# A change to a kernel

A Trainium2 kernel in raw Bass. Each change is traced through the code before it is run; then its result is given, and at the end why.

## The inputs

From the reference program:

~~~python
kernel_name = 'mk_seq_preln_d1_jaxref_r4_e9fa6a'
~~~

The reference program's inputs, by name, type and shape:

~~~text
L0_attn_x: float32 [2, 2048, 256]
L0_attn_Wq: float32 [256, 256]
L0_attn_bq: float32 [256]
L0_attn_Wk: float32 [256, 256]
L0_attn_bk: float32 [256]
L0_attn_Wv: float32 [256, 256]
L0_attn_bv: float32 [256]
L0_attn_Wo: float32 [256, 256]
L0_attn_bo: float32 [256]
L0_ffn_rW1: float32 [256, 512]
L0_ffn_rb1: float32 [512]
L0_ffn_rW2: float32 [512, 4]
L0_ffn_rb2: float32 [4]
L0_ffn_We1: float32 [4, 256, 1024]
L0_ffn_be1: float32 [4, 1024]
L0_ffn_We2: float32 [4, 1024, 256]
L0_ffn_be2: float32 [4, 256]
~~~

## The kernel

This version passes the check below. Parts that the changes do not touch are left out, as marked.

~~~python
from contextlib import ExitStack
import numpy as np
import concourse.bass as bass
from concourse import mybir
F32 = mybir.dt.float32
F32R = mybir.dt.float32r
BF16 = mybir.dt.bfloat16
ALU = mybir.AluOpType
ACT = mybir.ActivationFunctionType
AXIS = mybir.AxisListType
I32 = mybir.dt.int32
U32 = mybir.dt.uint32
P = 128
BATCH, SEQ, DIM = 2, 2048, 256
HEADS = 16
HD = DIM // HEADS
TOKENS = BATCH * SEQ
TILES = TOKENS // P
BT = 4
BLOCK = BT * P
BLOCKS = TOKENS // BLOCK
BPS = SEQ // BLOCK
ST = SEQ // P
KD = DIM // P
NHEADS = BATCH * HEADS
EXPERTS, HIDDEN, RHID = 4, 1024, 512
MH = HIDDEN // P
MR = RHID // P
JUMP, LOCAL_STRENGTH, WINDOW, EPS = 0.6, 0.4, 3, 1e-10
# ... lines 30 to 32 left out
STACK = HD * len(Q_ROWS)
SROWS = STACK + PIECES
ROW_TILES = 2
ROW_TILE = P // ROW_TILES
SPLIT = SEQ // ROW_TILES
STACK_ROWS = ROW_TILE + SROWS
STACK_DMAS = 2 * ROW_TILES * len(Q_ROWS)
WIN = P + 2 * WINDOW
BAND = BT * WIN + 2 * WINDOW
LOOK = 21
SHIFT_AT = 12
QUAD = 32
PER_TOKEN = 2
SLOTS = 512
ST_TILES = SLOTS // P
HALF_TILE = SLOTS // 2
REGION = TOKENS
XS_ROWS = EXPERTS * REGION + SLOTS
GATE_AT, ID_AT, ROW = DIM, DIM + EXPERTS, DIM + 8
CHUNK = 512
W_CHUNKS = 2 * DIM * HIDDEN // (P * CHUNK)
STEPS = TOKENS // HALF_TILE
HALF_TILES = PER_TOKEN * TOKENS // HALF_TILE + EXPERTS - 1
EARLY = PER_TOKEN * SEQ // SLOTS - EXPERTS + 1
SINGLES = EXPERTS + (HALF_TILES - EXPERTS) % 2
LATE = (HALF_TILES - SINGLES) // 2 - EARLY
PAIRS = EARLY + LATE
MOE_TILES = PAIRS + SINGLES
TILE_COL = list(range(EARLY))
for single in range(SINGLES):
    TILE_COL += range(EARLY + single * LATE // SINGLES, EARLY + (single + 1) * LATE // SINGLES)
    TILE_COL.append(PAIRS + single)
TILE_BT = [BT if col < PAIRS else BT // 2 for col in TILE_COL]
BT_UPTO = [sum(TILE_BT[:n]) for n in range(MOE_TILES + 1)]
def ds(start, size):
    return bass.ds(start, size)
def twice(engine, pairs, body):
    with engine.Fori(0, pairs - 1) as i:
        body(i, False)
    body(pairs - 1, True)
def wait_apart(engine, count, sem, value, held, held_value):
    if isinstance(value, int):
        engine.wait_ge(sem, value)
    else:
        engine.reg_mov(count, value)
        engine.wait_ge(held, held_value)
        engine.wait_ge(sem, count)
def load_stack(sp, dram, which, rows, stack, n, split, signal):
    for h in range(ROW_TILES):
        toks = slice(h * SPLIT, (h + 1) * SPLIT) if split else slice(0, SEQ)
        for j, c in enumerate(rows):
            row = h * ROW_TILE + j * HD
            sp.dma_start(stack[row:row + HD, :].bitcast(F32),
                         dram["qk_pieces"][which, ds(n, 1), :, c, toks].squeeze(0)).then_inc(signal, 16)
def load_max(sp, dram, q_stack, k_stack, n, signal):
    load_stack(sp, dram, 0, Q_ROWS, q_stack, n, False, signal)
    load_stack(sp, dram, 1, K_ROWS, k_stack, n, True, signal)
def load_score(sp, dram, q_stack, k_stack, n, signal):
    load_stack(sp, dram, 0, Q_ROWS, q_stack, n, True, signal)
    load_stack(sp, dram, 1, K_ROWS, k_stack, n, False, signal)
def mix_heads(nc, keep, out, i, m):
    b, kt = i // BPS, (i % BPS) * BT
    band, o, v = keep["band"], *(keep[n].rearrange("p b t h d -> p b t (h d)")[:, b, :, m * P:(m + 1) * P] for n in "ov")
    for t in range(BT):
        nc.tensor.matmul(out[:, t * P:(t + 1) * P], o[:, kt + t, :], keep["jump"][:], start=t == 0, stop=False)
    for t in range(BT):
        q0, q1 = max(0, t * P - WINDOW), min(BLOCK, (t + 1) * P + WINDOW)
# ... lines 100 to 109 stand in the diff
    def sem(name):
        return ctx.enter_context(nc.semaphore(name))
    x_sb, v_sb, ident, max_q, max_k = (keep[n] for n in ("x", "v", "ident", "max_q0", "max_k0"))
    w = {"q": sb("w_q", [P, KD, DIM]), "k": sb("w_k", [P, KD, DIM]), "v": keep["w_v"]}
    bias_v, xnT = keep["bias_v"], keep["xnT"]
    bias_qk = sb("bias_qk", [P, 2, KD])
    half = sb("half", [P, BT])
    stats = [sb(f"stats{u}", [P, BT, 6]) for u in range(2)]
    mv = [sb(f"mv{u}", [P, BT, 2]) for u in range(2)]
    var = [sb(f"var{u}", [P, BT]) for u in range(2)]
    rstd = [sb(f"rstd{u}", [P, BT]) for u in range(2)]
    xn = [sb(f"xn{u}", [P, BT, DIM]) for u in range(2)]
    pieces = [sb(f"pieces{u}", [P, 2, KD, PIECES, BLOCK], F32R) for u in range(2)]
    psum = keep["psum"]
    ps_t = psum[:, 0:2, :]
    ps_qk = [psum[:, 4 + j, :] for j in range(2 * KD)]
    QK = 2 * KD
    ident_in, weights_in, pool_set = sem("ident_in"), sem("weights_in"), sem("pool_set")
    biases_in = keep["biases_in"]
    x_in = [sem(f"x_in{u}") for u in range(2)]
    stats_done, mv_done, var_ready, rstd_ready = sem("stats_done"), sem("mv_done"), sem("var_ready"), sem("rstd_ready")
    xn_ready, t_ready, xnT_ready = sem("xn_ready"), sem("t_ready"), keep["xnT_ready"]
    qk_ready, piece_hi, piece_lo = sem("qk_ready"), sem("piece_hi"), keep["piece_lo"]
    stored, first_stack = keep["stored"], keep["first_stack"]
    pairs = BLOCKS // 2
    def peeled(engine, body):
        body(0, True, False)
        with engine.Fori(1, pairs - 1) as i:
            body(i, False, False)
        body(pairs - 1, False, True)
    @block.sync
    def _(sp):
        def load_x(n, u):
            sp.dma_start(x_sb[:, ds(n * BT, BT), :],
                         dram["x"].rearrange("(n p) f -> p n f", p=P)[:, ds(n * BT, BT), :]).then_inc(x_in[u], 16)
        def load_w(n, signal):
            sp.dma_start(w[n][:], dram[f"w{n}T"].rearrange("(k p) n -> p k n", p=P)).then_inc(signal, 16)
        load_x(0, 0)
        sp.dma_start(ident[:], dram["ident"]).then_inc(ident_in, 16)
        load_w("q", weights_in)
        load_x(1, 1)
        load_w("k", weights_in)
        for dst, src in ((bias_qk[:, 0, :], dram["bq"]), (bias_qk[:, 1, :], dram["bk"]),
                         (bias_v[:], dram["bv"].rearrange("(o f) -> o f", o=1).partition_broadcast(P)),
                         (keep["jump"][:], dram["jump"])):
            sp.dma_start(dst, src).then_inc(biases_in, 16)
        load_w("v", biases_in)
        with sp.Fori(1, pairs) as i:
            for u in range(2):
                sp.wait_ge(x_in[u], 16 * i)
                load_x(2 * i + u, u)
        for seq in range(BATCH):
            with sp.Fori(seq * BPS // 2, (seq + 1) * BPS // 2) as i:
                for u in range(2):
                    n = 2 * i + u
                    for qk in range(2):
                        for m in range(KD):
                            sp.wait_ge(piece_lo, QK * n + 2 * qk + m + 1)
                            head = seq * HEADS + m * (HEADS // KD)
                            dst = dram["qk_pieces"][qk, head:head + HEADS // KD, :, :, ds((n % BPS) * BLOCK, BLOCK)]
                            sp.dma_start(dst.rearrange("h d c t -> (h d) c t"),
                                         pieces[u][:, qk, m, :, :].bitcast(F32)).then_inc(stored[u], 16)
            for u in range(2):
                sp.wait_ge(stored[u], 16 * QK * (seq + 1) * BPS // 2)
            if seq == 0:
                load_max(sp, dram, max_q, max_k, 0, first_stack)
    @block.gpsimd
    def _(pool):
        nc.gpsimd.memset(half[:], -0.5).then_inc(pool_set, 1)
        nc.gpsimd.memset(v_sb[:, :, 0], 0.0).then_inc(pool_set, 1)
        nc.gpsimd.memset(v_sb[:, :, ST + 1], 0.0).then_inc(pool_set, 1)
# ... lines 181 to 281 left out
def attend(nc, ctx, dram, keep, block):
    def sb(name, shape, dt=F32):
        return ctx.enter_context(nc.sbuf_tensor(name, shape, dt))
    def sem(name):
        return ctx.enter_context(nc.semaphore(name))
    x_sb, v_sb, o_sb, ident = (keep[n] for n in ("x", "v", "o", "ident"))
# ... lines 288 to 292 left out
    w_v, bias_v, xnT = keep["w_v"], keep["bias_v"], keep["xnT"]
    w_r1 = sb("w_r1", [P, KD, RHID])
    bias_o = sb("bias_o", [P, DIM])
    v_ones = [sb(f"v_ones{u}", [P, ST, QUAD]) for u in range(2)]
    probs = [sb(f"probs{c}", [P, SEQ]) for c in range(2)]
    heads_sb = sb("heads_sb", [P, BLOCK])
    heads_tok = sb("heads_tok", [P, BLOCK])
    part_max, neg_max, shift, shift_row = (keep[n] for n in ("part_max", "neg_max", "shift", "shift_row"))
    inv_sum = sb("inv_sum", [P, ST])
    w_raw = sb("w_raw", [P, CHUNK])
    w_pair = sb("w_pair", [P, 2, CHUNK], F32R)
# ... lines 304 to 309 left out
    CH = BPS
    CHUNKS = (0, 2, 1, 3)
# ... lines 312 to 314 left out
    def unit(n, kb, c, ends=False):
        after = (kb > HEADS_AT + 1) + (kb > SHIFT_AT + 1 and not ends)
# ... lines 317 to 321 left out
    def count_of(at):
        return at[0] + at[1] + 1
    def bank_of(at):
        return ps_s[at[1] % RING]
    SHIFT_DMAS = PIECES * ROW_TILES
    PARTS = 2
# ... lines 328 to 334 left out
        keep[n] for n in ("biases_in", "xnT_ready", "piece_lo", "stored", "first_stack"))
# ... lines 336 to 338 left out
    v_in = sem("v_in")
# ... lines 340 to 348 left out
    pairs = NHEADS // 2
# ... lines 350 to 362 left out
    def v_tiles(b, vb):
        return v_sb[:, ds(b // BPS, 1), ds(1 + (b % BPS) * BT + 2 * vb, 2), :, :].squeeze(1)
    @block.sync
    def _(sp):
# ... lines 367 to 376 left out
        for dst, src in ((w_o[:], dram["woT"].rearrange("(k p) n -> p k n", p=P)),
                         (w_r1[:], dram["rW1"].rearrange("(k p) n -> p k n", p=P)),
                         (w_r2[:], dram["rW2"].rearrange("(k p) n -> p k n", p=P)),
                         (b_r1[:], dram["rb1"]),
                         (bias_o[:], dram["bo"].rearrange("(o f) -> o f", o=1).partition_broadcast(P))):
            sp.dma_start(dst, src).then_inc(route_in, 16)
        sp.wait_ge(first_copied, 1)
        load_shift(0)
        sp.dma_start(keep["band"][:], dram["band"][0]).then_inc(keep["band_in"], 16)
        def load_chunk(n):
            sp.dma_start(w_raw[:], dram["we"][ds(n, 1)].squeeze(0)).then_inc(w_in, 16)
        def store_chunk(n):
            sp.wait_ge(w_lo, n + 1)
            sp.dma_start(dram["w_split"][ds(n, 1)].squeeze(0), w_pair[:].bitcast(F32)).then_inc(w_stored, 16)
        def pad_slots(n):
            sp.dma_start(dram["xs"][ds(n * SLOTS, SLOTS), :], dram["pads"]).then_inc(pads_in, 16)
        pad_slots(NHEADS)
        sp.dma_start(dram["out"][TOKENS:, :], dram["pads"][:, 0:DIM]).then_inc(pads_in, 16)
        load_chunk(0)
        def body(i, last):
            for u in range(2):
                n = 2 * i + u
                if not last:
                    sp.wait_ge(m_ready, 2 * ST * (n + 1))
                    load_max(sp, dram, max_q[u], max_k[u], n + 2, max_in[u])
                pad_slots(n)
                store_chunk(n)
                if not (last and u):
                    load_chunk(n + 1)
                if not (last and u):
                    sp.wait_ge(exp_done, count_of(shift_unit(n)))
                    load_shift(1 - u)
                if not last:
                    sp.wait_ge(s_ready, count_of(unit(n, ST - 1, CH - 1)))
                    load_score(sp, dram, score_q[u], score_k[u], n + 2, score_in[u])
        twice(sp, pairs, body)
    @block.gpsimd
    def _(pool):
        for u in range(2):
            pool.wait_ge(stored[u], 16 * QK * BLOCKS // 2)
        pool.wait_ge(biases_in, 16 * 5)
        for u in range(2):
            for h in range(ROW_TILES):
                row = h * ROW_TILE
                nc.gpsimd.memset(score_k[u][row + QUAD:row + SROWS, :].bitcast(F32), 1.0).then_inc(ones_set, 1)
                pool.wait_ge(ones_set, ROW_TILES * u + h + 1)
        for u in range(2):
            nc.gpsimd.memset(v_ones[u][:], 1.0).then_inc(ones_set, 1)
            pool.wait_ge(ones_set, SCORE_ONES + u + 1)
        nc.gpsimd.memset(heads_sb[:], 1.0).then_inc(o_copied, 1)
        pool.wait_ge(o_copied, 1)
        def stage(n, u):
            nc.gpsimd.tensor_copy(v_ones[u][:, :, 0:HD], v_sb[:, n // HEADS, 1:ST + 1, n % HEADS, :]
                                  ).then_inc(v_in, 1)
        def add_bias(b):
            for vb in range(VB):
                pool.wait_ge(v_copied, VB * b + vb + 1)
                nc.gpsimd.tensor_tensor(v_tiles(b, vb), v_tiles(b, vb),
                                        bias_v[:].rearrange("p (o h d) -> p o h d", o=1, d=HD)
                                        .broadcast_to([P, 2, HEADS, HD]), ALU.add).then_inc(v_biased, 1)
        with pool.Fori(0, BPS) as b:
            add_bias(b)
        pool.wait_ge(v_biased, VB * BPS)
        stage(0, 0)
        pool.wait_ge(v_in, 1)
        stage(1, 1)
# ... lines 443 to 448 stand in the diff
        nc.gpsimd.tensor_tensor(w_r1_lo[:], w_r1[:], w_r1_hi[:].bitcast(F32), ALU.subtract).then_inc(route_split, 1)
        pool.wait_ge(route_split, 2)
        nc.gpsimd.tensor_tensor(x_sb[:], x_sb[:], bias_o[:].unsqueeze(1).broadcast_to([P, TILES, DIM]),
                                ALU.add).then_inc(route_split, 1)
        pool.wait_ge(route_split, 3)
        def split_shift(m):
            pool.wait_ge(shift_step, m + 1)
            if m == 1:
                pool.wait_ge(first_tr, 1)
            elif m > 1:
                pool.wait_ge(s_ready, count_of(shift_unit(m - 2)))
            nc.gpsimd.tensor_copy(shift[:, 0, :], neg_max[:]).then_inc(shift_hi, 1)
            pool.wait_ge(shift_hi, m + 1)
            nc.gpsimd.tensor_tensor(shift[:, 1, :], neg_max[:], shift[:, 0, :].bitcast(F32), ALU.subtract
                                    ).then_inc(shift_ready, 1)
        def normalise(n):
            tok = heads_tok[:].rearrange("p (c b e) -> p c b e", c=BT, b=BPS)
            inv = inv_sum[:].rearrange("p (c b) -> p c b", c=BT)
            pool.wait_ge(inv_ready, n + 1)
            out = o_sb[:, (n - 1) // HEADS, :, (n - 1) % HEADS, :] if n > 0 else keep["spare"]
            out = out.rearrange("p (b c) d -> p c b d", c=BT)
            nc.gpsimd.tensor_tensor(out, tok[:, :, :, 0:HD], inv.unsqueeze(3).broadcast_to([P, BT, BPS, HD]),
                                    ALU.mult).then_inc(tok_used, 1)
        def split_chunk(n):
            pool.wait_ge(w_in, 16 * (n + 1))
            pool.wait_ge(w_stored, 16 * (n + 1))
            nc.gpsimd.tensor_copy(w_pair[:, 0, :], w_raw[:]).then_inc(w_hi, 1)
            pool.wait_ge(w_hi, n + 1)
            nc.gpsimd.tensor_tensor(w_pair[:, 1, :], w_raw[:], w_pair[:, 0, :].bitcast(F32), ALU.subtract
                                    ).then_inc(w_lo, 1)
        pool.sem_inc(w_stored, 16)
        for n in range(NHEADS):
            split_chunk(n)
            normalise(n)
            if n + 1 < NHEADS:
                split_shift(n + 1)
            if n + 2 < NHEADS:
# ... lines 486 to 491 stand in the diff
        def maxima(g, t):
            for p in range(2):
                dve.wait_ge(m_ready, 2 * g + p + 1)
                nc.vector.tensor_reduce(part_max[:, t, p:p + 1], ps_m[p].rearrange("q b f -> q (b f)"),
                                        axis=AXIS.X, op=ALU.max).then_inc(m_read, 1)
        def split_shift(m):
            dve.wait_ge(m_read, 2 * ST * (m + 1))
            if not isinstance(m, int) or m > 0:
                dve.wait_ge(shift_ready, m)
            nc.vector.tensor_reduce(neg_max[:], part_max[:], axis=AXIS.X, op=ALU.max, negate=True
                                    ).then_inc(shift_step, 1)
            dve.wait_ge(shift_step, m + 1)
        def invert(n):
            tok = heads_tok[:].rearrange("p (c b e) -> p c b e", c=BT, b=BPS)
            inv = inv_sum[:].rearrange("p (c b) -> p c b", c=BT)
            dve.wait_ge(exp_done, count_of(heads_unit(n)))
            nc.vector.reciprocal(inv, tok[:, :, :, HD]).then_inc(inv_ready, 1)
        for t in range(ST):
            maxima(t, t)
        split_shift(0)
        dve.wait_ge(shift_step, 1)
        nc.vector.tensor_copy(shift[:, 0, :], neg_max[:]).then_inc(shift_hi, 1)
        dve.wait_ge(shift_hi, 1)
        nc.vector.tensor_tensor(shift[:, 1, :], neg_max[:], shift[:, 0, :].bitcast(F32), ALU.subtract
                                ).then_inc(shift_ready, 1)
        for t in range(LOOK - ST):
            maxima(ST + t, t)
        def body(i, last):
            for u in range(2):
                n = 2 * i + u
                for kb in range(ST):
                    ahead = kb + LOOK - ST
                    if not (last and u + ahead // ST > 0):
                        maxima(ST * (n + 1) + ahead, ahead % ST)
                    if kb == HEADS_AT + 1:
                        invert(n)
                    if ahead == ST - 1 and not (last and u):
                        split_shift(n + 1)
        twice(dve, pairs, body)
        dve.wait_ge(last_copied, 1)
        tok = heads_tok[:].rearrange("p (c b e) -> p c b e", c=BT, b=BPS)
        nc.vector.reciprocal(inv_sum[:].rearrange("p (c b) -> p c b", c=BT), tok[:, :, :, HD]).then_inc(inv_ready, 1)
    @block.scalar
    def _(act):
        act.sem_inc(pv_done, PV_OPEN)
        def exp(n, kb, c, ends):
            at, chunk = unit(n, kb, c, ends), CHUNKS[c]
            if c == 0:
                act.wait_ge(pv_done, ST * n + kb - 1 + PV_OPEN)
            act.wait_ge(s_ready, count_of(at))
            nc.scalar.activation(probs[kb % 2][:, chunk * BLOCK:(chunk + 1) * BLOCK], bank_of(at), ACT.Exp,
                                 scale=float(HD) ** -0.5).then_inc(exp_done, 1)
        def copy_shift(at):
            act.wait_ge(s_ready, count_of(at))
            nc.scalar.activation(shift_row[:], bank_of(at)[0:PIECES * ST, 0:P], ACT.Copy).then_inc(exp_done, 1)
        def copy_tok(n):
            if not isinstance(n, int) or n > 0:
                act.wait_ge(tok_used, n)
            act.wait_ge(s_ready, count_of(heads_unit(n)))
            nc.scalar.activation(heads_tok[:], bank_of(heads_unit(n)), ACT.Copy).then_inc(exp_done, 1)
        def copy_o(n):
            act.wait_ge(pv_done, ST * (n + 1) + PV_OPEN)
            nc.scalar.activation(heads_sb[:], ps_o, ACT.Copy).then_inc(o_copied, 1)
        def copy_v(b, vb, bank):
            act.wait_ge(v_ready, VB * b + vb + 1)
            nc.scalar.activation(v_tiles(b, vb), bank.rearrange("p (t h d) -> p t h d", t=2, d=HD), ACT.Copy
# ... lines 558 to 570 left out
        def body(i, last):
            for u in range(2):
                n = 2 * i + u
                ends = last and u == 1
                for kb in range(ST):
                    nxt = (n, kb + 1) if kb < ST - 1 else (n + 1, 0)
                    more = not (ends and kb == ST - 1)
                    for c in range(CH):
                        if more:
                            exp(*nxt, c, ends)
# ... lines 581 to 584 left out
                    if kb == SHIFT_AT and not ends:
# ... lines 586 to 589 left out
        act.wait_ge(tok_used, NHEADS)
        nc.scalar.activation(heads_tok[:], ps_tr, ACT.Copy).then_inc(last_copied, 1)
    @block.tensor
    def _(pe):
        count = pe.alloc_register("attend_count")
        def maxima(g, t, u, p):
            if not isinstance(g, int) or g > 0:
                pe.wait_ge(m_read, 2 * g + p - 1)
            for h in (1, 0):
                rows = slice(h * ROW_TILE, h * ROW_TILE + STACK)
                last = nc.tensor.matmul(ps_m[p][:, h, :], max_q[u][rows, t * P:(t + 1) * P],
                                        max_k[u][rows, p * BLOCK:(p + 1) * BLOCK], start=True, stop=True)
            last.then_inc(m_ready, 1)
        def wait_bank(at):
            if not isinstance(at[0], int) or at[0] + at[1] >= RING:
                pe.wait_ge(exp_done, at[0] + at[1] - RING + 1)
        def scores(n, kb, u, c, ends):
            at = unit(n, kb, c, ends)
            wait_bank(at)
            h, part = CHUNKS[c] // ROW_TILES, CHUNKS[c] % ROW_TILES
            rows = slice(h * ROW_TILE, h * ROW_TILE + SROWS)
            nc.tensor.matmul(bank_of(at), score_k[u][rows, kb * P:(kb + 1) * P],
                             score_q[u][rows, part * BLOCK:(part + 1) * BLOCK], start=True, stop=True
                             ).then_inc(s_ready, 1)
        def values(n, kb, u, part, ends):
            if part == 0:
                pe.wait_ge(exp_done, count_of(unit(n, kb, CH - 1, ends)))
                if kb == 0:
                    pe.wait_ge(o_copied, n + 1)
            at = part * BLOCK // PARTS
            for j in range(BPS):
                last = nc.tensor.matmul(ps_o[QUAD * j:QUAD * (j + 1), at:at + BLOCK // PARTS], v_ones[u][:, kb, :],
                                        probs[kb % 2][:, j * BLOCK + at:j * BLOCK + at + BLOCK // PARTS],
# ... lines 623 to 631 left out
        def project_v(r, t):
# ... lines 633 to 636 left out
            for k in range(KD):
                last = nc.tensor.matmul(ps_v[r][:, t * DIM:(t + 1) * DIM], xnT[:, b, k, toks], w_v[:, k, :],
                                        start=k == 0, stop=k == KD - 1)
            if t == 1:
                last.then_inc(v_ready, 1)
        pe.wait_ge(biases_in, 16 * 5)
        pe.wait_ge(xnT_ready, BLOCKS)
        for vt in range(V_AHEAD):
            project_v(vt // 2, vt % 2)
        pe.wait_ge(piece_lo, QK * BLOCKS)
        pe.wait_ge(first_stack, 16 * STACK_DMAS)
        for t in range(LOOK):
            if t == ST:
                pe.wait_ge(ones_set, POOL_SET)
                pe.wait_ge(max_in[1], 16 * STACK_DMAS)
            for p in range(2):
                half = 2 * t + p
                if half == SHIFT_HALF:
                    pe.wait_ge(shift_ready, 1)
                    transpose_shift(ps_shift).then_inc(first_tr, 1)
                maxima(t, t % ST, t // ST, p)
                if half == FIRST_SCORES:
                    pe.wait_ge(v_copied, BANKS - 1)
                    pe.wait_ge(score_in[0], 16 * STACK_DMAS)
                    pe.wait_ge(shift_in[0], 16 * SHIFT_DMAS)
                if half >= FIRST_SCORES:
                    scores(0, 0, 0, half - FIRST_SCORES, False)
                for vt in range(v_tiles_before(half), v_tiles_before(half + 1)):
                    project_v(vt // 2, vt % 2)
        pe.wait_ge(v_copied, BANKS)
        def body(i, last):
            for u in range(2):
                n = 2 * i + u
                ends = last and u == 1
                pe.wait_ge(v_in, n + 1)
                for kb in range(ST):
                    ahead = kb + LOOK - ST
                    g, mu = ST * (n + 1) + ahead, (u + 1 + ahead // ST) % 2
                    more_maxima = not (last and u + ahead // ST > 0)
                    more_scores = not (last and u == 1 and kb == ST - 1)
                    nxt = (n, kb + 1, u) if kb < ST - 1 else (n + 1, 0, 1 - u)
                    if ahead == ST and more_maxima:
                        pe.wait_ge(max_in[mu], 16 * STACK_DMAS * (i + 1 + u))
                    if kb == ST - 1 and more_scores:
                        pe.wait_ge(score_in[1 - u], 16 * STACK_DMAS * (i + 1 + u))
                        pe.wait_ge(shift_in[1 - u], 16 * SHIFT_DMAS * (i + 1 + u))
                    if more_scores:
                        scores(*nxt, 0, ends)
                    if more_maxima:
                        maxima(g, ahead % ST, mu, 0)
                    if more_scores:
                        scores(*nxt, 1, ends)
                    values(n, kb, u, 0, ends)
                    if more_scores:
                        scores(*nxt, 2, ends)
                    if more_maxima:
                        maxima(g, ahead % ST, mu, 1)
                    if more_scores:
                        scores(*nxt, 3, ends)
                    values(n, kb, u, 1, ends)
                    if kb == HEADS_AT:
                        wait_bank(heads_unit(n))
                        pe.wait_ge(o_copied, n + 1)
                        transpose_heads(bank_of(heads_unit(n))).then_inc(s_ready, 1)
                    if kb == SHIFT_AT and not ends:
                        wait_bank(shift_unit(n))
                        wait_apart(pe, count, shift_ready, n + 2, ones_set, POOL_SET)
                        transpose_shift(bank_of(shift_unit(n))[0:PIECES * ST, 0:P]).then_inc(s_ready, 1)
        twice(pe, pairs, body)
# ... lines 706 to 711 stand in the diff
        mix_heads(nc, keep, psum[:, 5, :], 0, 1).then_inc(keep["a_ready"][1], 1)
def route_and_experts(nc, ctx, dram, keep, block):
    def sb(name, shape, dt=F32):
        return ctx.enter_context(nc.sbuf_tensor(name, shape, dt))
    def sem(name):
        return ctx.enter_context(nc.semaphore(name))
    x_sb, v_sb, o_sb, ident, jump = (keep[n] for n in ("x", "v", "o", "ident", "jump"))
    w_o, w_r1_hi, w_r1_lo, w_r2, b_r1 = (keep[n] for n in ("w_o", "w_r1_hi", "w_r1_lo", "w_r2", "b_r1"))
    chosen, table = keep["chosen"], keep["table"]
    XROWS = 4
    band = keep["band"]
    half = sb("half_route", [P, BT])
    attnT = sb("attnT", [P, KD, BLOCK])
    stats = sb("stats_route", [P, BT, 6])
    mv = sb("mv_route", [P, BT, 2])
    var = sb("var_route", [P, BT])
    rstd = sb("rstd_route", [P, BT])
    xrow = [sb(f"xrow{u}", [P, BT, ROW]) for u in range(XROWS)]
    xT_hi, xT_lo = (sb(n, [P, KD, BLOCK], F32R) for n in ("route_xT_hi", "route_xT_lo"))
    rh = sb("rh", [P, MR, BLOCK])
    logitsT = sb("logitsT", [P, BLOCK])
    b_r2 = sb("b_r2", [P, EXPERTS])
    before = sb("before", [P, 2, EXPERTS, EXPERTS])
    numbers = sb("numbers", [P, 2 * EXPERTS + STEPS + 2 * PAIRS + SINGLES])
    ids = sb("ids", [P, TILES])
    counting = sb("counting", [P, 2, P])
    cuts = np.cumsum([0, EXPERTS, STEPS, PAIRS, EXPERTS, PAIRS, SINGLES])
    regions, half_steps, tile_at, expert_at, tile_slots, half_slots = (
        numbers[:, int(a):int(b)] for a, b in zip(cuts, cuts[1:]))
    odd_steps, even_steps = half_steps[:, 1::2], half_steps[:, 2::2]
    logits = sb("logits", [P, BT, EXPERTS])
    top = sb("top", [P, BT])
    below_top = sb("below_top", [P, BT, EXPERTS])
    prob = sb("prob", [P, BT, EXPERTS])
    beaten = sb("beaten", [P, BT, EXPERTS, EXPERTS])
    level = sb("level", [P, BT, EXPERTS, EXPERTS])
    rank = sb("rank", [P, BT, EXPERTS])
    mask = sb("mask", [P, BT, EXPERTS])
    pick = sb("pick", [P, PER_TOKEN, BT, EXPERTS])
    place = sb("place", [P, BT, EXPERTS])
    free_slot = sb("free_slot", [P, EXPERTS])
    picked = sb("picked", [P, PER_TOKEN, BT, EXPERTS])
    slot = sb("slot", [P, PER_TOKEN, BT])
    slot_at = [sb(f"slot_at{u}", [P, PER_TOKEN * BT], U32) for u in range(2)]
    count = sb("count", [P, EXPERTS])
    over = sb("over", [P, EXPERTS, STEPS])
    pairs_of = sb("pairs_of", [P, EXPERTS])
    halves_of = sb("halves_of", [P, EXPERTS])
    earlier = sb("earlier", [P, EXPERTS, EXPERTS])
    first_pair = sb("first_pair", [P, EXPERTS])
    first_half = sb("first_half", [P, EXPERTS])
    reached = sb("reached", [P, PAIRS, EXPERTS + 1])
    shift_of = sb("shift_of", [P, EXPERTS])
    by_expert = sb("by_expert", [P, PAIRS, EXPERTS])
    start_of = sb("start_of", [P, PAIRS])
    expert_of = sb("expert_of", [P, PAIRS])
    psum = keep["psum"]
    ps_a = [psum[:, 4, :], psum[:, 5, :]]
    ps_w = psum[:, 2:4, :]
    ps_t = psum[:, 0:2, :]
    ps_r = [psum[:, 6, :], psum[:, 7, :]]
    CELLS = BT * EXPERTS
    ps_place, ps_total = ps_a[0][:, 0:CELLS], ps_a[0][:, CELLS:CELLS + EXPERTS]
    half_set, consts_in = sem("half_set"), sem("route_consts_in")
    band_in, a_ready = keep["band_in"], keep["a_ready"]
    a_copied = [sem(f"a_copied{m}") for m in range(KD)]
# ... lines 778 to 795 left out
    ends = np.cumsum([0, BT * ROW, BT * ROW, SLOTS, SLOTS, MH + DIM, MH + DIM])
    xs0, xs1, h0, h1, biases0, biases1 = (x_at[:, int(a):int(b)] for a, b in zip(ends, ends[1:]))
    xs = [part.rearrange("p (t f) -> p t f", f=ROW) for part in (xs0, xs1)]
    h, biases = [h0, h1], [biases0, biases1]
    y = [x_sb[:, HALF * BT:HALF * BT + BT, :], attnT[:].rearrange("p k (a f) -> p (k a) f", f=DIM)]
    h_hi = [sb(f"h_hi{c}", [P, SLOTS], F32R)[:] for c in range(HALVES)]
    h_lo = [sb(f"h_lo{c}", [P, SLOTS], F32R)[:] for c in range(HALVES)]
    xT_hi0 = keep["w_end"][:, 0:KD * SLOTS].rearrange("p (k n) -> p k n", k=KD)
# ... lines 804 to 822 left out
        sem(n) for n in ("h_ready", "gelu_done", "h_hi_ready", "h_lo_ready", "h_used"))
    y_read, y_gated, out_stored = (sem(n) for n in ("y_read", "y_gated", "out_stored"))
    W1 = W_CHUNKS // 2
# ... lines 826 to 828 left out
    def _(sp):
        def all_partitions(name, pattern):
            return dram[name].rearrange(pattern, o=1).partition_broadcast(P)
        def load_band(i):
            sp.wait_ge(a_ready[KD - 1], i)
            sp.dma_start(band[:], dram["band"][i % BPS]).then_inc(band_in, 16)
# ... lines 835 to 847 left out
        def load_tile(i):
# ... lines 849 to 872 left out
            sp.dma_start(w[u][:, 0:W1].bitcast(F32),
                         dram["w_split"][ds(expert * W_CHUNKS, W1)].rearrange("c p s f -> p c s f")
# ... lines 875 to 882 left out
            sp.dma_start(w[u][:, W1:].bitcast(F32),
                         dram["w_split"][ds(expert * W_CHUNKS + W1, W_CHUNKS - W1)].rearrange("c p s f -> p c s f")
# ... lines 885 to 894 left out
    def _(pool):
# ... lines 896 to 902 left out
        def scatter(i):
            if i == 0:
                pool.wait_ge(keep["pads_in"], 16 * (NHEADS + 2))
            pool.wait_ge(slot_ready, i + 1)
            for c in range(PER_TOKEN):
                for t in range(BT):
                    at = slot_at[i % 2][:, c * BT + t:c * BT + t + 1]
                    nc.gpsimd.indirect_dma_start(dram["xs"], bass.IndirectOffsetOnAxis(ap=at, axis=0),
# ... lines 911 to 918 left out
        def store_rows(i):
# ... lines 920 to 928 left out
            for t in range(TILE_BT[i]):
                nc.gpsimd.indirect_dma_start(dram["out"],
                                             bass.IndirectOffsetOnAxis(ap=token[i % TOKEN_SETS][:, t:t + 1], axis=0),
# ... lines 932 to 996 left out
    def _(dve):
# ... lines 998 to 1104 left out
        def normalise(i):
# ... lines 1106 to 1127 left out
            for t in range(BT):
                last = nc.vector.tensor_scalar(row[:, t, 0:DIM], x_sb[:, i * BT + t, :],
# ... lines 1130 to 1157 left out
        def add_bias(i):
# ... lines 1159 to 1164 left out
            nc.vector.tensor_tensor(y[u][:, 0:bt, :], ps_y[u].rearrange("p b (t f) -> p (b t) f", f=DIM)[:, 0:bt, :],
                                    biases[u][:, MH:].unsqueeze(1).broadcast_to([P, bt, DIM]), ALU.add
                                    ).then_inc(y_read, 1)
        def weigh_rows(i):
# ... lines 1169 to 1171 left out
            nc.vector.tensor_tensor(y[u][:, 0:bt, :], y[u][:, 0:bt, :],
                                    gate[u][:, 0:bt].unsqueeze(2).broadcast_to([P, bt, DIM]), ALU.mult
# ... lines 1174 to 1219 left out
    def _(pe):
# ... lines 1221 to 1227 left out
        def projection(i):
# ... lines 1229 to 1232 left out
            for t in range(BT):
                for k in range(KD):
                    last = nc.tensor.matmul(ps_w[:, t // 2, (t % 2) * DIM:(t % 2 + 1) * DIM],
# ... lines 1236 to 1300 left out
        def hidden(i, m):
# ... lines 1302 to 1308 left out
            at, n = (m % 4) * P, TILE_BT[i] * P
            terms = [(c, xx, k) for c, xx in ((0, hi), (0, lo), (1, hi)) for k in range(KD)]
            for j, (c, xx, k) in enumerate(terms):
                last = nc.tensor.matmul(ps_h[m % PS_H][:, 0:n], w[u][:, 2 * k + m // 4, c, at:at + P], xx[:, k, 0:n],
                                        start=j == 0, stop=j == len(terms) - 1)
            last.then_inc(h_ready, 1)
        def output(i, m):
# ... lines 1316 to 1323 left out
                    pe.wait_ge(y_read, i - 1)
            pe.wait_ge(h_lo_ready, s + 1)
            chunk, at = W1 + m // 2, (m % 2) * DIM
            for t in range(TILE_BT[i]):
                toks = slice(t * P, (t + 1) * P)
                for j, (hs, c) in enumerate(((h_hi, 0), (h_hi, 1), (h_lo, 0))):
                    last = nc.tensor.matmul(ps_y[u][:, t // 2, (t % 2) * DIM:(t % 2 + 1) * DIM],
                                            hs[m % HALVES][:, toks], w[u][:, chunk, c, at:at + DIM],
                                            start=m == 0 and j == 0 and t % 2 == 0,
                                            stop=m == MH - 1 and j == 2 and t % 2 == 1)
            last.then_inc(h_used, 1)
        projection(0)
        heads(1)
        for i in range(BLOCKS):
            transposes(i)
            if i >= 1:
                router_logits(i - 1)
            if i >= 2:
                count_slots(i - 2)
            if i + 1 < BLOCKS:
                projection(i + 1)
            if i >= 1:
                transpose_logits(i - 1)
            if i + 2 < BLOCKS:
                heads(i + 2)
            if i == BLOCKS - 1:
                tile_transposes(0)
            router(i)
        count_slots(BLOCKS - 2)
        hidden(0, 0)
        router_logits(BLOCKS - 1)
        hidden(0, 1)
        transpose_logits(BLOCKS - 1)
        for i in range(MOE_TILES):
            for m in range(MH):
                if m == TURN and i + 1 < MOE_TILES:
                    tile_transposes(i + 1)
                if m + LAG < MH:
                    hidden(i, m + LAG)
                elif i + 1 < MOE_TILES:
                    hidden(i + 1, m + LAG - MH)
                output(i, m)
                if i == 0 and m == LAST_GATES:
                    count_slots(BLOCKS - 1)
def program(nc, dram):
    with ExitStack() as whole:
        def sb(name, shape, dt=F32):
            return whole.enter_context(nc.sbuf_tensor(name, shape, dt))
        def sem(name):
            return whole.enter_context(nc.semaphore(name))
        keep = {
            "x": sb("x_sb", [P, TILES, DIM]), "ident": sb("ident_sb", [P, P]), "jump": sb("jump_sb", [P, P]),
            "chosen": sb("chosen", [P, MOE_TILES, EXPERTS]), "table": sb("table", [P, 2, MOE_TILES], I32),
            "w_stored": sem("w_stored"), "pads_in": sem("pads_in"),
            "psum": whole.enter_context(nc.psum_tensor("psum", [P, 8, BLOCK], F32)),
        }
        dram["qk_pieces"] = nc.dram_tensor("qk_pieces", (2, NHEADS, HD, PIECES, SEQ), F32, kind="Internal").ap()
        dram["w_split"] = nc.dram_tensor("w_split", (EXPERTS * W_CHUNKS, P, 2, CHUNK), F32, kind="Internal").ap()
        dram["xs"] = nc.dram_tensor("xs", (XS_ROWS, ROW), F32, kind="Internal").ap()
        with ExitStack() as tokens:
            def token_sb(name, shape, dt=F32):
                return tokens.enter_context(nc.sbuf_tensor(name, shape, dt))
            keep["band"] = token_sb("band", [P, BAND])
            keep["band_in"], keep["a_ready"] = sem("band_in"), [sem(f"a_ready{m}") for m in range(KD)]
            keep["w_o"] = token_sb("w_o", [P, KD, DIM])
            for n in ("w_r1_hi", "w_r1_lo"):
# ... lines 1390 to 1395 stand in the diff
                keep["v"] = head_sb("v_sb", [P, BATCH, ST + 2, HEADS, HD])[:]
                keep["o"] = head_sb("o_sb", [P, BATCH, ST, HEADS, HD])[:]
                keep["spare"] = head_sb("spare", [P, ST, HD])[:]
                for n, toks in (("max_q0", SEQ), ("max_k0", SPLIT)):
# ... lines 1400 to 1405 stand in the diff
                    keep[n] = head_sb(n, shape, dt)
                for n in ("biases_in", "xnT_ready", "piece_lo", "first_stack"):
                    keep[n] = sem(n)
                keep["stored"] = [sem(f"stored{u}") for u in range(2)]
                with nc.Block() as block:
                    for stage in (project, attend):
                        with ExitStack() as ctx:
                            stage(nc, ctx, dram, keep, block)
            keep["w"] = [token_sb(f"w{u}", [P, W_CHUNKS, 2, CHUNK], F32R) for u in range(2)]
            keep["w_end"] = token_sb("w_end", [P, NHEADS * (ST + 2) * HD + (NHEADS + 1) * ST * HD - 4 * W_CHUNKS * CHUNK], F32R)
            with nc.Block() as block, ExitStack() as ctx:
                route_and_experts(nc, ctx, dram, keep, block)
def local_band():
    q, t = np.arange(SEQ)[:, None], np.arange(SEQ)[None, :]
    d = (q - t).astype(np.float32)
    k = np.where(np.abs(d) <= WINDOW, np.exp(-d ** 2 / np.float32(2.0 * LOCAL_STRENGTH ** 2)), np.float32(0))
    k = k / (k.sum(-1, keepdims=True, dtype=np.float32) + np.float32(EPS))
    k = (np.float32(1.0 - JUMP) * k).astype(np.float32)
    padded = np.zeros((SEQ + 2 * P, SEQ + 2 * P), np.float32)
    padded[P:-P, P:-P] = k
    band = np.zeros((BPS, P, BAND), np.float32)
    for j in range(BPS):
        start = P + j * BLOCK
        for t in range(BT):
            key = start + t * P
            band[j, :, t * WIN:(t + 1) * WIN] = padded[key - WINDOW:key + P + WINDOW, key:key + P].T
        halo = band[j, :, BT * WIN:]
        halo[96:, 0:WINDOW] = padded[start:start + WINDOW, start - P:start].T[96:]
        end = start + BLOCK
        halo[:96, WINDOW:] = padded[end - WINDOW:end, end:end + P].T[:96]
    return band
def kernel(**inputs):
    import concourse.bacc as bacc
    from concourse.bass_utils import run_bass_kernel_spmd
    a = {n.split("_", 2)[2]: np.asarray(v) for n, v in inputs.items() if n.startswith("L0_attn_")}
    f = {n.split("_", 2)[2]: np.asarray(v) for n, v in inputs.items() if n.startswith("L0_ffn_")}
    eye = np.eye(P, dtype=np.float32)
    j, e = np.arange(EXPERTS)[None, :], np.arange(EXPERTS)[:, None]
    pads = np.zeros((SLOTS, ROW), np.float32)
    pads[:, ID_AT] = TOKENS + np.arange(SLOTS)
    we1 = f["We1"].reshape(EXPERTS, KD, P, HIDDEN // CHUNK, CHUNK).transpose(0, 1, 3, 2, 4)
    we2 = f["We2"].reshape(EXPERTS, MH * DIM // CHUNK, CHUNK // DIM, P, DIM).transpose(0, 1, 3, 2, 4)
    we = np.concatenate([we1.reshape(EXPERTS, -1, P, CHUNK), we2.reshape(EXPERTS, -1, P, CHUNK)], axis=1)
    be = np.zeros((EXPERTS, P, MH + DIM), np.float32)
    be[:, :, :MH] = f["be1"].reshape(EXPERTS, MH, P).transpose(0, 2, 1)
    be[:, :, MH:] = f["be2"][:, None, :]
    numbers = np.concatenate([REGION * np.arange(EXPERTS), HALF_TILE * np.arange(STEPS),
                              np.arange(PAIRS), np.arange(EXPERTS), SLOTS * np.arange(PAIRS),
                              HALF_TILE * np.arange(SINGLES)])
    p, t = np.arange(P)[:, None], np.arange(P)[None, :]
    w_r2 = np.zeros((RHID, QUAD), np.float32)
    w_r2[:, :EXPERTS] = f["rW2"]
    def columns(v):
        return v.reshape(-1, P).T
    arrays = {
        "x": a["x"].reshape(TOKENS, DIM),
        "wqT": a["Wq"].T, "wkT": a["Wk"].T, "wvT": a["Wv"].T, "woT": a["Wo"].T,
        "bq": columns(a["bq"]), "bk": columns(a["bk"]), "bv": a["bv"], "bo": a["bo"],
        "rW1": f["rW1"], "rb1": columns(f["rb1"]), "rW2": w_r2, "rb2": f["rb2"],
        "we": we.reshape(-1, P, CHUNK), "be": be, "pads": pads, "numbers": numbers.astype(np.float32),
        "ids": (np.arange(TILES)[None, :] * P + p).astype(np.float32),
        "counting": np.stack([p < t, p < P + t], axis=1).astype(np.float32),
        "ident": eye, "jump": np.float32(JUMP) * eye, "band": local_band(),
        "before": np.stack([j > e, j < e]).astype(np.float32),
    }
    nc = bacc.Bacc("TRN2", target_bir_lowering=False, num_devices=1)
    arrays = {n: np.ascontiguousarray(v) for n, v in arrays.items()}
    dram = {n: nc.dram_tensor(f"in_{n}", v.shape, mybir.dt.from_np(v.dtype), kind="ExternalInput").ap()
            for n, v in arrays.items()}
    dram["out"] = nc.dram_tensor("out", (TOKENS + SLOTS, DIM), F32, kind="ExternalOutput").ap()
    program(nc, dram)
    r = run_bass_kernel_spmd(nc, [{f"in_{n}": v for n, v in arrays.items()}], core_ids=[0])
    return r.results[0]["out"][:TOKENS].reshape(BATCH, SEQ, DIM)
~~~

## The check

Each version is built for the chip and then run in the instruction-level simulator with its race detector on. The run must end, and the outputs must be finite and agree with the reference within bounds. A version can fail by a data race, a semaphore race, a deadlock, NaN or inf, wrong values, a read of memory that it has not written, or a refusal by the build. The simulator fills memory that was never written with NaN and refuses most reads of bytes that still belong to an earlier tile. The race detector takes semaphore waits and drains, with what follows from them, as order. Queue order serves between TensorE's matmuls and transposes, except in the row-tile case below; on another engine it does not order a compute instruction's write after an earlier compute instruction's read, whatever the distance. It also counts as data races, when nothing orders them, two engines on one PSUM bank and 32-partition quadrant, reads included; two matmuls from different row tiles of one tiling mode into one bank and quadrant; and two Pool instructions in which different Q7 cores both read or both write the same 16 partitions, the cores being counted from each operand's start partition. A wait on an engine's compute instruction covers its earlier compute instructions. Most reads of SBUF or PSUM bytes last written under another tensor's name are refused, padding included.

## Change 1, to the kernel above

~~~diff
--- before.py
+++ after.py
@@ -100,10 +100,9 @@
         c0 = t * WIN + q0 - (t * P - WINDOW)
         nc.tensor.matmul(out[:, q0:q1], v[:, kt + 1 + t, :], band[:, c0:c0 + q1 - q0],
                          start=False, stop=False)
-    for at, q0, c0 in ((kt, 0, BT * WIN), (kt + BT + 1, BLOCK - WINDOW, BT * WIN + WINDOW)):
-        last = nc.tensor.matmul(out[:, q0:q0 + WINDOW], v[:, at, :], band[:, c0:c0 + WINDOW],
-                                start=False, stop=q0 > 0)
-    return last
+    ends = bass.AP(out.tensor, out.offset, [out.ap[0], [BLOCK - WINDOW, 2], [1, WINDOW]])
+    return nc.tensor.matmul(ends, keep["edge"][i][:, m * P:(m + 1) * P],
+                            band[:, BT * WIN:].rearrange("p (e w) -> p e w", e=2), start=False, stop=True)
 def project(nc, ctx, dram, keep, block):
     def sb(name, shape, dt=F32):
         return ctx.enter_context(nc.sbuf_tensor(name, shape, dt))
@@ -443,6 +442,12 @@
         with pool.Fori(BPS, BLOCKS) as b:
             add_bias(b)
         pool.wait_ge(v_biased, VB * BLOCKS)
+        def edge(b):
+            kt, rows = (b % BPS) * BT, keep["edge"][b].rearrange("p (h d) -> p h d", d=HD)
+            nc.gpsimd.tensor_copy(rows[96:], v_sb[96:, b // BPS, kt]).then_inc(keep["edge_made"], 1)
+            pool.wait_ge(keep["edge_made"], 2 * b + 1)
+            nc.gpsimd.tensor_copy(rows[:96], v_sb[:96, b // BPS, kt + BT + 1]).then_inc(keep["edge_made"], 1)
+            pool.wait_ge(keep["edge_made"], 2 * b + 2)
         pool.wait_ge(route_in, 16 * 5)
         nc.gpsimd.tensor_copy(w_r1_hi[:], w_r1[:]).then_inc(route_split, 1)
         pool.wait_ge(route_split, 1)
@@ -486,6 +491,9 @@
                 pool.wait_ge(pv_done, ST * (n + 1) + PV_OPEN)
                 pool.wait_ge(v_in, n + 2)
                 stage(n + 2, n % 2)
+            if n < BLOCKS:
+                pool.wait_ge(v_in, n + 3)
+                edge(n)
         normalise(NHEADS)
     @block.vector
     def _(dve):
@@ -706,6 +714,7 @@
         pe.wait_ge(keep["band_in"], 16)
         pe.wait_ge(m_read, 2 * ST * NHEADS)
         pe.wait_ge(tok_used, HEADS)
+        pe.wait_ge(keep["edge_made"], 2 * BLOCKS)
         mix_heads(nc, keep, psum[:, 4, :], 0, 0).then_inc(keep["a_ready"][0], 1)
         pe.wait_ge(o_copied, NHEADS + 1)
         transpose_heads(ps_tr).then_inc(last_tr, 1)
@@ -1390,6 +1399,7 @@
                 keep[n] = token_sb(n, [P, KD, RHID], F32R)
             keep["w_r2"] = token_sb("w_r2", [P, MR, QUAD])
             keep["b_r1"] = token_sb("b_r1", [P, MR])
+            keep["edge_made"] = sem("edge_made")
             with ExitStack() as heads:
                 def head_sb(name, shape, dt=F32):
                     return heads.enter_context(nc.sbuf_tensor(name, shape, dt))
@@ -1400,6 +1410,9 @@
                     keep[n] = head_sb(n, [STACK_ROWS, toks], F32R)
                 keep["w_v"] = head_sb("w_v", [P, KD, DIM])
                 keep["bias_v"] = head_sb("bias_v", [P, DIM])
+                edge = head_sb("edge", [P, BLOCKS - KD - 1, DIM])
+                keep["edge"] = ([keep["w_v"][:, k, :] for k in range(KD)] + [keep["bias_v"][:]]
+                                + [edge[:, b, :] for b in range(BLOCKS - KD - 1)])
                 keep["xnT"] = keep["o"].rearrange("p s (b k t) h d -> p (s b) k (t h d)", b=BPS, k=KD)
                 for n, shape, dt in (("part_max", [P, ST, 2], F32), ("neg_max", [P, ST], F32),
                                      ("shift", [P, PIECES, ST], F32R), ("shift_row", [PIECES * ST, P], F32R)):
~~~

### Trace

1. Hunks, in order.
- `mix_heads`: two halo matmuls (K=128, 3 columns each) become one with 6 moving columns. It reads `keep["edge"][i]` and writes PSUM columns 0..2 and 509..511.
- Pool, before `route_in`: defines `edge(b)`, two copies from `v_sb` into `keep["edge"][b]`, counted in `edge_made`.
- Pool main loop: for n < 8, a wait on `v_in`, then `edge(n)`.
- PE tail of `attend`: waits `edge_made` >= 16 before `mix_heads` 0.
- `program`: a semaphore `edge_made`; `edge` as `head_sb` of [128, 5, 256], 5120 bytes per partition; `keep["edge"]` lists `w_v` (2), `bias_v` (1) and `edge` (5).

2. Arithmetic of the merged matmul. `halo[96:, 0:WINDOW]` is the only filled part of columns 0..2, and `halo[:96, WINDOW:]` of columns 3..5. Edge rows 96.. come from tile `kt`, rows ..95 from tile `kt + BT + 1`. Columns 0..2 therefore sum only the previous tile, and columns 3..5 only the next. For block 0, kt=0 is the zero pad; for block 3, kt=12 and 12+5=17=ST+1 is the other zero pad. Block 7 gives the same with sequence 1. The values match the removed pair.

3. Output operand. `[out.ap[0], [509, 2], [1, 3]]` names 0..2 and 509..511 in one 2 KiB bank, with 6 moving columns against 6 output columns. The stationary slice is 128 columns, `m * P:(m + 1) * P`, as for `o` and `v`. `start=False` accumulates on columns already written by the `jump` matmuls, whose bits the first of them cleared and all set. The group now ends with `stop=True` in one instruction. This is legal.

4. Does `edge(0)` overwrite `w_v` while PE still projects? At n=0 Pool has passed `pool.wait_ge(pv_done, ST * (n + 1) + PV_OPEN)`. That increment comes from `values`, issued after every `project_v`, and matmuls complete in order by the Trainium skill's TensorE page. The `w_v` reads are over. `bias_v` is read by Pool's own `add_bias`, and `pool.wait_ge(v_biased, VB * BLOCKS)` closes that before block 2's copy.

5. `v_in` counts: `stage(0)`, `stage(1)`, then `stage(2)` at n=0 gives 3 = n+3; at n=7 it is 10 = n+3. The waits can be met. `edge_made` goes 1, 2 for b=0 and 15, 16 for b=7; PE waits for 2*8=16. Pool reaches n=7 long before head 31 and needs nothing from the PE tail. No cycle appears. The two copies of a block are separated by waits, so no Q7 cores cross.

6. Shapes: `rows` is [128, 16, 16]; `v_sb[96:, s, kt]` is [32, 16, 16]. Both operands start at partition 96, or both at 0. Pool touches only SBUF. Legal.

7. Lifetime: who reads `keep["edge"]`, and when? The attend tail reads only block 0. The PE program of `route_and_experts` runs `heads(1)`, then `heads(i + 2)` for i=0..5, and the interleaving after `mix_heads` in attend implies blocks 1..7 are mixed there. The body of `heads` is left out, but the new list of eight entries and the wait for 16 fit only that use. By then the `heads` ExitStack has closed, so its addresses are handed out again.

8. Which names take the addresses? Offsets are from the start of `v_sb`. `v_sb` is 2*18*256*4=36864, `o_sb` 32768 and `spare` 1024, together 70656. `w` takes 2*32768=65536, and `w_end` is (9216+8448-16384)*4=5120, again 70656. So `w` and `w_end` exactly cover v, o and spare, and the tensors of `route_and_experts` begin where `max_q0` began. Counting from there: `max_q0` 0..8192, `max_k0` ..12288, `w_v` ..14336, `bias_v` ..15360, `edge` 15360..20480. Block 3 lies at 15360, block 4 at 16384..17408, block 5 at 17408..18432, block 7 at 19456..20480.

9. The route tensors in order: `half` 16, `attnT` 4096, `stats` 96, `mv` 32, `var` 16, `rstd` 16, then four `xrow` of 4*264*4=4224 each. With 32-byte rounding, `xrow[0]` starts at 4320, `xrow[1]` at 8544, `xrow[2]` at 12768 and `xrow[3]` at 16992..21216. Without rounding they shift by less than 50 bytes. `xrow[2]` thus covers blocks 1, 2, 3 and the head of block 4; `xrow[3]` covers the rest of 4 and all of 5, 6 and 7.

10. Are those bytes written before the reads? `normalise(i)` writes `row[:, t, 0:DIM]`, with `row` from a set of XROWS=4. PE order: iteration 2 issues `transposes(2)`, `projection(3)`, `heads(4)`; iteration 3 issues `transposes(3)`, then `heads(5)`. The transposes of block i need its normalised rows. Row t=3 of `xrow[2]` is at 15936..16960, overlapping block 4 at 16384..16960. Row t=0 of `xrow[3]` starts at 16992 and its columns reach 18016, inside block 5. Hence `heads(4)` and `heads(5)` read bytes last written under the name `xrow`, after those writes.

11. Does something shield the earlier blocks? `v` and `o` survive because `w` and `w_end` are written late; nothing comparable is printed for `xrow`. `heads(3)` is issued in iteration 1 after `projection(2)`, while `normalise(2)` rewrites bytes 15360..16384. No printed line orders the two, so a race is possible there, though the waits of `normalise` are left out. Any early fill of the spare columns of `xrow` would hit block 1 too; those lines are left out.

12. Weighing: arithmetic, counts and write hazards inside `attend` hold. The edge rows do not outlive the heads scope. The race at `heads(3)` depends on unseen waits; the read at `heads(4)`/`heads(5)` of bytes holding `xrow` data follows from the issue order. The forecast is a refused read of another tensor's data, with a data race as the nearest alternative.

Verdict before the run: it reads memory that it has not written, or goes out of bounds (chance of passing: 6 in 100).

### Result

The version failed with a data race.

~~~text
RaceCondition: Single-core race (core 0)
READ(w_v) without proper synchronization with prior op WRITE(xrow2) which is Pool instruction #256, but this READ is only synchronized with Pool instructions through #252.
Prior Instruction I-6517 :  PL Memset out=[dt.float32@xrow2_set+260:[[1056, 128], [264, 4], [1, 4]]] mode=Const constant=0  update:S[half_set]++1
Current Instruction I-9498 :  PE Matmult out=[dt.float32@psum_set+2048:[[4096, 128], [509, 2], [1, 3]]] in=[dt.float32@band_set+536:[[542, 128], [1, 6]], dt.float32@w_v_set+256:[[512, 128], [1, 128]]] start_tensor_calc=False stop_tensor_calc=True tile_size=(128, 128) tile_position=(0, 0)  update:S[a_ready0]++1
~~~

## Trying a fix

Step 11 foresaw this: the memset of `xrow2` from element 260 is the early fill; `w_v_set+256` is block 1's edge, read for `a_ready0`. All eight edges need reserved bytes until `heads(7)`; late-written `h_hi` and `h_lo` can share them, adding no space.

~~~diff
--- before.py
+++ after.py
@@ -808,6 +808,6 @@
     h, biases = [h0, h1], [biases0, biases1]
     y = [x_sb[:, HALF * BT:HALF * BT + BT, :], attnT[:].rearrange("p k (a f) -> p (k a) f", f=DIM)]
-    h_hi = [sb(f"h_hi{c}", [P, SLOTS], F32R)[:] for c in range(HALVES)]
-    h_lo = [sb(f"h_lo{c}", [P, SLOTS], F32R)[:] for c in range(HALVES)]
+    h_hi = [keep["edge_end"][:, c * SLOTS:(c + 1) * SLOTS] for c in range(HALVES)]
+    h_lo = [keep["edge_end"][:, (HALVES + c) * SLOTS:(HALVES + c + 1) * SLOTS] for c in range(HALVES)]
     xT_hi0 = keep["w_end"][:, 0:KD * SLOTS].rearrange("p (k n) -> p k n", k=KD)
     xT = [(xT_hi0, sb("xT_lo0", [P, KD, SLOTS], F32R)[:]), (xT_hi[:], xT_lo[:])]
@@ -1407,9 +1407,9 @@
                 keep["o"] = head_sb("o_sb", [P, BATCH, ST, HEADS, HD])[:]
                 keep["spare"] = head_sb("spare", [P, ST, HD])[:]
-                for n, toks in (("max_q0", SEQ), ("max_k0", SPLIT)):
-                    keep[n] = head_sb(n, [STACK_ROWS, toks], F32R)
                 keep["w_v"] = head_sb("w_v", [P, KD, DIM])
                 keep["bias_v"] = head_sb("bias_v", [P, DIM])
                 edge = head_sb("edge", [P, BLOCKS - KD - 1, DIM])
+                for n, toks in (("max_q0", SEQ), ("max_k0", SPLIT)):
+                    keep[n] = head_sb(n, [STACK_ROWS, toks], F32R)
                 keep["edge"] = ([keep["w_v"][:, k, :] for k in range(KD)] + [keep["bias_v"][:]]
                                 + [edge[:, b, :] for b in range(BLOCKS - KD - 1)])
@@ -1427,4 +1427,5 @@
             keep["w"] = [token_sb(f"w{u}", [P, W_CHUNKS, 2, CHUNK], F32R) for u in range(2)]
             keep["w_end"] = token_sb("w_end", [P, NHEADS * (ST + 2) * HD + (NHEADS + 1) * ST * HD - 4 * W_CHUNKS * CHUNK], F32R)
+            keep["edge_end"] = token_sb("edge_end", [P, BLOCKS * DIM], F32R)
             with nc.Block() as block, ExitStack() as ctx:
                 route_and_experts(nc, ctx, dram, keep, block)
~~~

`w_v`, `bias_v` and `edge` now follow `spare`, and `edge_end` reserves exactly their 8192 bytes. With HALVES likely 2, the four hidden tiles fill it and the space total is unchanged. Their writes likely follow `h_ready`, which PE raises after `heads(7)`, so the edge reads are ordered first. The left-out users of these tiles are the main risk; a second fault in the later mixing could also appear. Chance of passing: 84 in 100.

The patched version was refused by the build.

~~~text
IndexError: slice (Some(2048), Some(2560), None) for dimension 1 is out of range [0, 2048] for [128, 2048]
  line 1490, in kernel: program(nc, dram)
  line 1431, in program: route_and_experts(nc, ctx, dram, keep, block)
  line 811, in route_and_experts: h_lo = [keep["edge_end"][:, (HALVES + c) * SLOTS:(HALVES + c + 1) * SLOTS] for c in range(HALVES)]
~~~

### A second try, on top of the first

The run shows that the first patch fell short; its cause was not yet tested, since the build stopped before any simulation. The message refuses the slice 2048 to 2560 of `edge_end`, whose row holds BLOCKS * DIM = 2048 elements, or four tiles of SLOTS = 512. The patched `h_lo` starts at (HALVES + c) * SLOTS, so 2048 means HALVES + c = 4. With HALVES = 2, c would stop at 1 and the last slice would end at 2048. `h_hi` passed, so HALVES is 3 or 4; the guess of 2 was drawn from `h`, which has two tiles. The repair must let four of the 2 * HALVES split tiles lie in `edge_end` and allocate the rest as before, which keeps the space total unchanged for either value.

~~~diff
--- before.py
+++ after.py
@@ -808,6 +808,8 @@
     h, biases = [h0, h1], [biases0, biases1]
     y = [x_sb[:, HALF * BT:HALF * BT + BT, :], attnT[:].rearrange("p k (a f) -> p (k a) f", f=DIM)]
-    h_hi = [keep["edge_end"][:, c * SLOTS:(c + 1) * SLOTS] for c in range(HALVES)]
-    h_lo = [keep["edge_end"][:, (HALVES + c) * SLOTS:(HALVES + c + 1) * SLOTS] for c in range(HALVES)]
+    shared = BLOCKS * DIM // SLOTS
+    h_split = [keep["edge_end"][:, c * SLOTS:(c + 1) * SLOTS] for c in range(shared)]
+    h_split += [sb(f"h_split{c}", [P, SLOTS], F32R)[:] for c in range(2 * HALVES - shared)]
+    h_hi, h_lo = h_split[:HALVES], h_split[HALVES:]
     xT_hi0 = keep["w_end"][:, 0:KD * SLOTS].rearrange("p (k n) -> p k n", k=KD)
     xT = [(xT_hi0, sb("xT_lo0", [P, KD, SLOTS], F32R)[:]), (xT_hi[:], xT_lo[:])]
~~~

Four tiles fill `edge_end` exactly and 2 * HALVES - 4 are allocated anew, so every slice is in range and the route scope takes as many bytes as before. The edge bytes hold until the hidden tiles are split, which likely waits on `h_ready`, raised by PE after `heads(7)`. The original race has not been retested, so a left-out early user of these tiles or a second fault could still show. Chance of passing: 84 in 100.

The patched version passed the check.

The run confirms that the edges now outlive the `heads` scope without the reported race; the patched version was not run on a chip. It cures the fault, adds no wait and gives up no part of the change. "All eight edges" is one too many: block 0's edge is last read in `attend`, and of the others only block 7's must last until `heads(7)`, each earlier one until the `heads` call of its own block. HALVES = 2 was a guess that the build refuted, and the order behind `h_ready` rests on left-out lines.

## Why change 1 failed

The rule that decides is in the check's race detector and the Trainium skill's overview: engines run independently, and unsynchronized access to shared memory is a hazard. Before the change the halo matmuls read `v` directly, whose addresses `w` alone covers, so no tensor that `route_and_experts` allocates lay on their operand. A chip would be harmed: edge values can become zeros (not run).

The trace in hindsight. Steps 8 and 9 found the reused addresses correctly. Step 12 went wrong: it ranked "a refused read of another tensor's data" first, leaning on step 10. That step's order is sound, since `transposes(2)` and `transposes(3)` need the rows that `normalise` writes, but its reads come late, and an unordered read before them ends the run first.

The change adds no wait to the route stage, and no earlier wait had a reason to order `xrow` writes against edge reads. An unordered pair was therefore the leading suspicion. The first edge read there in PE order is `heads(1)`, before `heads(4)` or `heads(5)`.

Step 11 named the right place, and step 12 then weighed only `heads(3)`. `ROW = DIM + 8`, against a `normalise` write of `row[:, t, 0:DIM]`, shows columns needing another writer. Step 11's range 15360..16384 for `normalise(2)` is slightly too wide: by step 9's addresses the printed write skips the spare columns at 15904..15936.

The forecast refusal at `heads(4)` and `heads(5)` has the same cause. In the patched version `xrow` no longer shares those bytes; split hidden tiles do, and `hidden(0, 0)` is issued after the last mixing.

To carry over. When a change keeps a buffer in use beyond the scope that allocated it, lay out by byte which later tensors take its addresses, padding columns included. Then check that every late read is ordered before each new write to its bytes, since waits written before the sharing existed were not made to order that pair.
